# Layernorm, linear projection and decayed neighbour aggregation with a residual add

A Trainium2 kernel in Tile, and a series of changes to it. Each change is traced through the code, then its result is given.

The kernel transposes and normalises `x` on PE, ACT, DVE and Pool, projects it with `weight`, and keeps the result in `hr` as two float32r parts. It then walks 64 half-row tiles of `adj` in 16 units: each tile is converted to mask bytes, transposed on PE, and turned into neighbour ranks by triangular matmuls, and the ranks become powers of one half that weight the matmuls into one PSUM accumulator per group of 512 rows. A small Python model of the five engines picks an order of tasks from `needs`, ranks, hold times and the counted places of the pools. Tasks are emitted in that order, each of PE, DVE, ACT and Pool is pinned to it by `add_manual_dep`, and Tile supplies the semaphores and slots. Gaps on PE before the first `spread` are filled with `warm` matmuls into the unused tile `none`.

## The reference

~~~python
import numpy as np
import jax
import jax.numpy as jnp
def _softmax(x, axis=-1):
    return jax.nn.softmax(x, axis=axis)
def _gelu(x):
    return jax.nn.gelu(x, approximate=True)
def _silu(x):
    return jax.nn.silu(x)
def _sigmoid(x):
    return jax.nn.sigmoid(x)
def _layernorm(x, axis=-1, eps=1e-5):
    m = jnp.mean(x, axis=axis, keepdims=True)
    v = jnp.var(x, axis=axis, keepdims=True)
    return (x - m) / jnp.sqrt(v + eps)
def _scatter_add(tgt, idx, src, axis=0):
    return tgt.at[idx].add(src)
def _segment_sum(src, seg, n):
    return jax.ops.segment_sum(src, seg, n)
kernel_name = 'mk_adj_preln_d1_adj_64_b566e2'
def setup_inputs(seed: int = 0):
    np.random.seed(seed)
    _w = jnp.asarray
    def _rec_inputs():
        import jax
        import jax.numpy as jnp
        _gk = jax.random.key(seed)
        x = -9.806e-05 + 1 * jax.random.normal(jax.random.fold_in(_gk, 1), (4096, 64), jnp.float32)
        _w = (1.0 + jnp.arange(4096, dtype=jnp.float32)) ** -0.5
        _w = _w / _w.mean()
        _pij = jnp.clip(0.00390625 * _w[:, None] * _w[None, :], 0.0, 1.0)
        _a = jax.random.uniform(jax.random.fold_in(_gk, 2), (4096, 4096)) < _pij
        _af = _a.astype(jnp.float32)
        adj = _af
        return x, adj
    x, adj = _rec_inputs()
    def _L0_gnn_setup():
        import jax, jax.numpy as jnp
        import numpy as np
        N, D_IN, D_OUT = (8192, 64, 64)
        MAX_NEIGH = 100
        DECAY = 0.5
        key = jax.random.key(seed)
        k1, k2, k3, k4 = jax.random.split(key, 4)
        stdv = 1.0 / np.sqrt(D_OUT)
        inputs = {'input': jax.random.normal(k1, (N, D_IN), dtype=jnp.float32), 'adj': jax.random.randint(k2, (N, N), 0, 2).astype(jnp.float32), 'weight': jax.random.uniform(k3, (D_IN, D_OUT), minval=-stdv, maxval=stdv, dtype=jnp.float32), 'bias': jax.random.uniform(k4, (D_OUT,), minval=-stdv, maxval=stdv, dtype=jnp.float32)}
        return inputs
    _L0_gnn_all = _L0_gnn_setup()
    _L0_gnn_in = {k: v for k, v in _L0_gnn_all.items() if k in ('weight', 'bias', )}
    del _L0_gnn_all
    return {
        "x": x,
        "adj": adj,
        "L0_gnn_weight": _L0_gnn_in["weight"],
        "L0_gnn_bias": _L0_gnn_in["bias"],
    }
def reference(x, adj, L0_gnn_weight, L0_gnn_bias):
    import jax
    import jax.numpy as jnp
    def _L0_gnn_ref(input, adj, weight, bias):
        import jax, jax.numpy as jnp
        import numpy as np
        N, D_IN, D_OUT = (8192, 64, 64)
        MAX_NEIGH = 100
        DECAY = 0.5
        support = input @ weight
        mask = (adj != 0).astype(support.dtype)
        rank = jnp.cumsum(mask, axis=1)
        deg = rank[:, -1:]
        k = jnp.minimum(deg, float(MAX_NEIGH))
        pos = rank - (deg - k)
        w = mask * jnp.where(pos > 0, DECAY ** (k - pos), 0.0)
        out = w @ support + bias
        return out
    h = jnp.maximum(_layernorm(x, axis=-1), 0.0)
    x = x + _L0_gnn_ref(h, adj, L0_gnn_weight, L0_gnn_bias)
    return x
~~~

## The kernel

This version passes the check below.

~~~python
from contextlib import ExitStack
import concourse.bass as bass
import concourse.tile as tile
from concourse import mybir
from concourse.masks import make_identity
from concourse._compat import with_exitstack
F32 = mybir.dt.float32
F32R = mybir.dt.float32r
BF16 = mybir.dt.bfloat16
F16 = mybir.dt.float16
I8 = mybir.dt.int8
I32 = mybir.dt.int32
U32 = mybir.dt.uint32
U8 = mybir.dt.uint8
AF = mybir.ActivationFunctionType
ALU = mybir.AluOpType
AX = mybir.AxisListType
PE_E, DVE_E, ACT_E, POOL_E = (nc_engine for nc_engine in (
    mybir.EngineType.PE, mybir.EngineType.DVE, mybir.EngineType.Activation, mybir.EngineType.Pool))
MAX_NEIGH = 100
EPS = 1e-5
OFF = 104
SUB = 32
UNIT = 2.0 ** -9
LN2 = 0.6931471805599453
@with_exitstack
def kernel_body(
    ctx: ExitStack,
    tc: tile.TileContext,
    x: bass.AP,
    adj: bass.AP,
    weight: bass.AP,
    bias: bass.AP,
    out: bass.AP,
):
    nc = tc.nc
    P = 128
    N, D = x.shape
    B = N // P
    E = 4
    H = 2
    HB = B // H
    CB = HB // E
    RT = N // P
    HT = RT // H
    TG = 4
    W = TG * P
    G = RT // TG
    UNITS = [(g, c * P * E, n) for g in range(G) for c, n in ((4, 4), (0, 4))]
    U = len(UNITS)
    UT = [(u, tt) for u in range(U) for tt in range(TG)]
    NT = len(UT)
    POS = [sum(UNITS[v][2] for v, _ in UT[:n]) // 2 for n in range(NT + 1)]
    NP = 2 * CB
    QUICK = (U - 1, 0), (U - 1, 4)
    PARTED = 5, 6, 7
    NA = 8
    NV = 5
    NB = 2
    const = ctx.enter_context(tc.tile_pool(name="const", bufs=1))
    setup = ctx.enter_context(tc.tile_pool(name="setup", bufs=1))
    apool = ctx.enter_context(tc.tile_pool(name="apool", bufs=NA))
    bpool = ctx.enter_context(tc.tile_pool(name="bpool", bufs=6))
    mpool = ctx.enter_context(tc.tile_pool(name="mpool", bufs=3))
    wpool = ctx.enter_context(tc.tile_pool(name="wpool", bufs=NP + 4))
    dpool = ctx.enter_context(tc.tile_pool(name="dpool", bufs=2))
    bhpool = ctx.enter_context(tc.tile_pool(name="bhpool", bufs=3))
    opool = ctx.enter_context(tc.tile_pool(name="opool", bufs=1))
    ps_t = ctx.enter_context(tc.tile_pool(name="ps_t", bufs=NB, space=bass.MemoryType.PSUM))
    ps_v = ctx.enter_context(tc.tile_pool(name="ps_v", bufs=NV, space=bass.MemoryType.PSUM))
    ps_a = ctx.enter_context(tc.tile_pool(name="ps_a", bufs=1, space=bass.MemoryType.PSUM))
    adj_v = adj.rearrange("(r p t) n -> p r t n", r=H, t=HT)
    out_v = out.rearrange("(r p t) d -> p r t d", r=H, t=HT)
    tiles = {}
    xt = mpool.tile([P, CB, W, 2], F16, name="mt").rearrange("p c i e -> p (c i e)").bitcast(F32)
    xr = const.tile([P, H, HT, D], F32, name="xr")
    xr_v = x.rearrange("(r p t) d -> p r t d", r=H, t=HT)
    def load(n):
        u, tt = UT[n]
        g, c0, cb = UNITS[u]
        t = g * TG + tt
        tiles[n] = apool.tile([P, N // H], F32, tag="a_sb", name="a_sb")
        nc.sync.dma_start(tiles[n][:, :cb * E * P], adj_v[:, t // HT, t % HT, c0:c0 + cb * E * P])
    def fetch(r):
        nc.sync.dma_start(xr[:, r, :, :], xr_v[:, r, :, :])
    w2 = setup.tile([P, H, D], F32, name="w2")
    bias_sb = const.tile([P, 1], F32, name="bias_sb")
    def load_rest():
        nc.sync.dma_start(bias_sb[:D], bias.rearrange("(d o) -> d o", o=1))
    junk = setup.tile([P, 2 * P], BF16, name="junk")
    nc.vector.memset(junk, 0.0)
    nc.vector.memset(w2, 0.0)
    nc.vector.memset(bias_sb, 0.0)
    for h in range(H):
        nc.scalar.dma_start(w2[h * D:(h + 1) * D, h, :], weight)
    pi = setup.tile([P, 6], I32, name="pi")
    nc.gpsimd.iota(pi[:, 0:1], pattern=[[0, 1]], base=0, channel_multiplier=1)
    bits = setup.tile([P, 5], I32, name="bits")
    for i, b in enumerate((4, 96, 3, 31, 24)):
        nc.gpsimd.memset(bits[:, i:i + 1], b)
    thr, later, excess = {}, {}, {}
    for cb in sorted({cb for g, c0, cb in UNITS}):
        thr[cb] = setup.tile([P, 4, SUB], F32, name=f"thr{cb}")
        later[cb] = const.tile([P, 2, P], F16, name=f"later{cb}")
        excess[cb] = const.tile([P, 1], F32, name=f"excess{cb}")
        nc.gpsimd.memset(thr[cb], 4096.0)
        nc.gpsimd.iota(thr[cb][:, :, 4:4 + 4 * cb].rearrange("p j (a f c) -> p j a f c", f=2, c=4),
                       pattern=[[1, 4]] + [[32, 2]] * (cb == CB) + [[16, 2], [4, 4]], base=0, channel_multiplier=0,
                       allow_small_or_imprecise_dtypes=True)
        nc.gpsimd.memset(thr[cb][:, :, 0:1], -1.0)
    idx = setup.tile([P, 2, 4, SUB], F32, name="idx")
    nc.gpsimd.iota(idx, pattern=[[8, 2], [1, 4], [0, SUB]], base=4, channel_multiplier=0, allow_small_or_imprecise_dtypes=True)
    base = 257 * OFF + 1088 * (OFF - SUB + 1)
    fours = setup.tile([P, 2, 4], F32, name="fours")
    nc.gpsimd.iota(fours[:, 0, :], pattern=[[1, 4]], base=20, channel_multiplier=0, allow_small_or_imprecise_dtypes=True)
    for i, c in enumerate((1088 * UNIT, 2.0 ** 23 * UNIT, base * UNIT // 1, base * UNIT % 1)):
        nc.gpsimd.memset(fours[:, 1, i:i + 1], c)
    lane = setup.tile([P, 4, SUB], F32, name="lane")
    nc.gpsimd.iota(lane, pattern=[[0, 4], [1, SUB]], base=0, channel_multiplier=0, allow_small_or_imprecise_dtypes=True)
    ident = const.tile([P, P], F32, name="ident")
    make_identity(nc, ident)
    less = setup.tile([P, H, D], F32, name="less")
    nc.vector.memset(less, 0.0)
    ones = setup.tile([P, H], F32, name="ones")
    nc.vector.memset(ones, 0.0)
    for h in range(H):
        nc.vector.memset(ones[h * D:(h + 1) * D, h:h + 1], 1.0)
    for h in range(H):
        q = slice(h * D, (h + 1) * D)
        nc.vector.tensor_scalar(less[q, h, :], ident[q, q], -1.0 / D, None, op0=ALU.add)
    tri = const.tile([P, P], F16, name="tri")
    nc.gpsimd.memset(tri, 1.0)
    nc.gpsimd.affine_select(out=tri, in_=tri, compare_op=ALU.is_gt, fill=0.0, base=0,
                            pattern=[[-1, P]], channel_multiplier=1)
    nc.gpsimd.affine_select(out=tri.rearrange("p (b l) -> p b l", l=SUB), in_=tri.rearrange("p (b l) -> p b l", l=SUB),
                            compare_op=ALU.is_ge, fill=0.0, base=SUB - 1, pattern=[[SUB, 4], [0, SUB]], channel_multiplier=-1)
    nc.gpsimd.affine_select(out=tri, in_=tri, compare_op=ALU.not_equal, fill=-float(OFF), base=0,
                            pattern=[[-1, P]], channel_multiplier=1)
    band = const.tile([P, 2 * SUB - 4], F16, name="band")
    nc.gpsimd.memset(band, 0.0)
    for q in range(4):
        nc.gpsimd.memset(band[q * SUB:(q + 1) * SUB, SUB - 4 + q:SUB - 3 + q], 1.0)
    over = setup.tile([P, 1], F16, name="over")
    nc.gpsimd.memset(over, 136.0)
    floor = const.tile([P, 1], F32, name="floor")
    nc.gpsimd.memset(floor, -38.0 * LN2)
    pf = setup.tile([P, 6], F32, name="pf")
    row = pf[:, 4:5]
    where = const.tile([P, 2, P], F16, name="where")
    one = setup.tile([P, 1], F32, name="one")
    used = setup.tile([P, 2], F32, name="used")
    def order_of(cb):
        sub = setup.tile([P, 2], F32, name=f"sub{cb}")
        nc.vector.scalar_tensor_tensor(sub[:, 0:1], pf[:, 1:2], 8.0 if cb == CB else 2.0, pf[:, 3:4], op0=ALU.mult, op1=ALU.add)
        nc.vector.scalar_tensor_tensor(sub[:, 0:1], pf[:, 2:3], 0.125, sub[:, 0:1], op0=ALU.mult, op1=ALU.add)
        nc.vector.tensor_scalar(sub[:, 1:2], sub[:, 0:1], 16.0, None, op0=ALU.add)
        nc.vector.memset(sub[:1, 0:1], 4000.0)
        for f in range(2):
            nc.vector.tensor_scalar(later[cb][:, f, :], thr[cb].rearrange("p j r -> p (j r)"), sub[:, f:f + 1], used[:, f:f + 1],
                                    op0=ALU.is_lt, op1=ALU.mult)
    def constants(n):
        if n == 0:
            nc.vector.tensor_tensor(pi[:, 1:], pi[:, 0:1].to_broadcast([P, 5]), bits, op=ALU.bitwise_and)
            nc.vector.tensor_copy(pf, pi)
            nc.vector.tensor_scalar(used, pf[:, 5:6].to_broadcast([P, 2]), 8.0, None, op0=ALU.is_equal)
            nc.vector.memset(used[:1, 0:1], 1.0)
            nc.vector.tensor_scalar(one, row, 20.0, -1.0, op0=ALU.is_ge, op1=ALU.mult)
        elif n == 1:
            col = setup.tile([P, 5], F32, name="col")
            nc.vector.scalar_tensor_tensor(col[:, :4], fours[:, 0, :], row, fours[:, 1, :], op0=ALU.is_equal, op1=ALU.mult)
            nc.vector.reduce_sum(col[:, 4:5], col[:, 1:4], axis=AX.X)
            fixed = setup.tile([P, 4, SUB], F32, name="fixed")
            nc.vector.tensor_scalar(fixed, lane, col[:, 0:1], col[:, 4:5], op0=ALU.mult, op1=ALU.add)
            row4 = setup.tile([P, 1], F32, name="row4")
            nc.vector.tensor_scalar(row4, row, -4.0, None, op0=ALU.add)
            pick = setup.tile([P, 2, P], F32, name="pick")
            idx_v = idx.rearrange("p a j l -> p a (j l)")
            nc.vector.tensor_scalar(pick, idx_v, row, 2.0 ** -8, op0=ALU.is_equal, op1=ALU.mult)
            nc.vector.scalar_tensor_tensor(pick, idx_v, row4, pick, op0=ALU.is_equal, op1=ALU.add)
            nc.vector.scalar_tensor_tensor(where, pick, 256 * UNIT,
                                           fixed.rearrange("p j l -> p (j l)").unsqueeze(1).to_broadcast([P, 2, P]),
                                           op0=ALU.mult, op1=ALU.add)
    hr = const.tile([P, B, 2, D], F32R, name="hr")
    xs = setup.tile([P, B, D], F32, name="xs")
    sq = xs.rearrange("p (b s) d -> p b (s d)", s=2)
    rx = setup.tile([P, HB, P], F32, name="rx")
    none = ps_a.tile([P, W], F32, tag="acc", name="none")
    def warm(n):
        for i in range(n):
            nc.tensor.matmul(none[:, :2 * P], junk[:, :P], junk, start=True, stop=True)
    pxs, sqs, ns = {}, {}, {}
    def turn(h, t0):
        pv = pxs[h, t0] = ps_v.tile([P, P, 4], F32, tag="v", name="px")
        for t in range(4):
            nc.tensor.transpose(pv[:D, :, t], xr[:, h, t0 + t, :], ident)
    def turned(h, t0):
        to = xt.rearrange("d (p t) -> d p t", t=HT)[h * D:(h + 1) * D, :, t0:t0 + 4]
        nc.scalar.activation(to, pxs.pop((h, t0))[:D], AF.Copy)
    def center(n):
        pxs[n] = ps_v.tile([P, W], F32, tag="v", name="pc")
        nc.tensor.matmul(pxs[n], less.rearrange("p h d -> p (h d)"), xt[:, n * W:(n + 1) * W], start=True, stop=True)
    def groups(of, n):
        return of[:, 4 * n:4 * n + 4, :].rearrange("p j (c l) -> p c j l", l=SUB)
    def square(n):
        nc.scalar.activation(groups(sq, n), pxs[n].rearrange("p (c j l) -> p c j l", c=4, j=4), AF.Square, scale=D ** -0.5)
    def relu(n):
        nc.scalar.activation(groups(rx, n), pxs.pop(n).rearrange("p (c j l) -> p c j l", c=4, j=4), AF.Relu)
    def spread(n):
        if n == 0:
            pxs["var"] = ps_a.tile([P, W], F32, tag="acc", name="pd")
        for b in range(4 * n, 4 * n + 4):
            nc.tensor.matmul(pxs["var"][:, H * b:H * (b + 1)], sq[:, b, :], ones, start=True, stop=True)
    def root():
        var, ns["y"], ns["t"] = (setup.tile([P, HB, H], F32, name=n) for n in ("var", "y", "t"))
        nc.vector.tensor_scalar(var, pxs.pop("var")[:, :HB * H].rearrange("p (b h) -> p b h", h=H), EPS, 2.0 ** -76, op0=ALU.add, op1=ALU.mult)
        nc.vector.tensor_scalar(ns["y"].bitcast(I32), var.bitcast(I32), 1, None, op0=ALU.logical_shift_right)
        nc.vector.tensor_scalar(ns["y"].bitcast(I32), ns["y"].bitcast(I32), -1.0, 1597463007.0, op0=ALU.mult, op1=ALU.add)
        ns["v"] = var
    def power():
        y, t, v = ns["y"], ns["t"], ns["v"]
        nc.gpsimd.tensor_scalar(v, v, -0.5, None, op0=ALU.mult)
        for i in range(3):
            nc.gpsimd.tensor_tensor(t, y, y, op=ALU.mult)
            nc.gpsimd.tensor_tensor(t, t, v, op=ALU.mult)
            nc.gpsimd.tensor_scalar(t, t, 1.5, None, op0=ALU.add)
            nc.gpsimd.tensor_tensor(y, y, t, op=ALU.mult)
    def support(n):
        pp = pxs["s", n] = ps_v.tile([P, 4, H, D], F32, tag="v", name="pp")
        for b in range(4):
            nc.tensor.matmul(pp[:, b, :, :], rx[:, 4 * n + b, :], w2.rearrange("p h d -> p (h d)"), start=True, stop=True)
    def scale(n):
        nc.vector.tensor_mul(xs.rearrange("p (h b) d -> p b h d", h=H)[:, 4 * n:4 * n + 4, :, :], pxs.pop(("s", n)),
                             ns["y"][:, 4 * n:4 * n + 4, :].unsqueeze(3).to_broadcast([P, 4, H, D]))
    def piece(h, i):
        return slice(h * HB + i * HB // 2, h * HB + (i + 1) * HB // 2)
    def first(h, i):
        nc.scalar.activation(hr[:, piece(h, i), 0, :], xs[:, piece(h, i), :], AF.Copy)
    def second(h, i):
        nc.vector.tensor_sub(hr[:, piece(h, i), 1, :], xs[:, piece(h, i), :], hr[:, piece(h, i), 0, :].bitcast(F32))
    def count(cb):
        r = SUB * cb
        px = pxs["count", cb] = ps_v.tile([P, W], F32, tag="v", name="pn")
        nc.tensor.matmul(px[:, :1], later[cb][:r, 1, :], over[:r], start=True, stop=True)
    def counted(cb):
        nc.vector.tensor_scalar(excess[cb], pxs.pop(("count", cb))[:, :1], one, None, op0=ALU.add)
    low, codes, masks, words, wts, accs, tots, pts, sums8, behind, vs, signed = {}, {}, {}, {}, {}, {}, {}, {}, {}, {}, {}, (4, 5)
    def convert(n):
        cb = UNITS[UT[n][0]][2]
        m8 = bpool.tile([P, CB * P, E], U8, name="m8")
        m_v, a_v = m8[:, :cb * P, :], tiles.pop(n)[:, :cb * P * E]
        if cb == CB:
            m_v, a_v = m_v.rearrange("p q e -> p e q"), a_v.rearrange("p (e q) -> p e q", e=E)
        else:
            m_v, a_v = m_v.rearrange("p q (a f) -> p a f q", f=2), a_v.rearrange("p (f a q) -> p a f q", f=2, a=2)
        if n in signed:
            nc.scalar.activation(m_v.bitcast(I8), a_v, AF.Sign)
        else:
            nc.vector.tensor_scalar(m_v, a_v, 0.0, 64.0, op0=ALU.not_equal, op1=ALU.add)
        words[n] = m8
    def transpose(n, c0, c1):
        u, tt = UT[n]
        if tt == 0 and c0 == 0:
            masks[u] = mpool.tile([P, CB, W, 2], F16, name="mt")
        if c0 == 0:
            pts[n] = ps_t.tile([P, CB, P], F32, tag="t", name="pt")
        m32 = words[n].rearrange("p q e -> p (q e)").bitcast(F32)
        for c in range(c0, c1):
            nc.tensor.transpose(pts[n][:, c, :], m32[:, c * P:(c + 1) * P], ident)
    def settle(n):
        u, tt = UT[n]
        cb = UNITS[u][2]
        mw = masks[u].rearrange("p c i e -> p c (i e)").bitcast(U32)[:, :cb, tt * P:(tt + 1) * P]
        pt = pts.pop(n).bitcast(U32)[:, :cb, :]
        words.pop(n)
        if n in signed:
            nc.vector.tensor_scalar(mw, pt, 0x01010101, 0x40404040, op0=ALU.bitwise_and, op1=ALU.bitwise_or)
        else:
            nc.vector.tensor_copy(mw, pt)
    def totals(u):
        tot = pts[u, "n"] = ps_t.tile([P, W], F32, tag="t", name="tot")
        for a in range(2):
            for c in range(UNITS[u][2]):
                nc.tensor.matmul(tot[SUB * c:SUB * (c + 1), :], band[:, SUB - 12 - 4 * a:2 * SUB - 12 - 4 * a],
                                 masks[u][:, c, :, a], start=(a == 0), stop=(a == 1), skip_group_check=True)
    def bytes_of(u, f):
        r = SUB * UNITS[u][2]
        if u not in sums8:
            sums8[u] = dpool.tile([P, 2, W], F16, name="sums8")
        return sums8[u][:r, f, :], pts[u, "n"][:r].bitcast(U8).rearrange("p (i f) -> p f i", f=4)[:, 1 + f, :]
    def split(u):
        nc.scalar.activation(*bytes_of(u, 0), AF.Copy)
    def divide(u):
        nc.vector.tensor_copy(*bytes_of(u, 1))
    def halved(u):
        pts.pop((u, "n"))
    def carry(u):
        nc.gpsimd.tensor_copy(sums8[u][:1, 0, :], behind[u - 1][:1, :])
    def suffix(u):
        cb = UNITS[u][2]
        r = SUB * cb
        sums = sums8.pop(u)
        px = pts[u, "s"] = ps_t.tile([P, W], F32, tag="t", name="ps")
        for f in range(2):
            nc.tensor.matmul(px, later[cb][:r, f, :], sums[:r, f, :], start=(f == 0), stop=(f == 1))
    def clamp(u):
        behind[u] = bhpool.tile([P, W], F16, name="behind")
        nc.vector.tensor_scalar(behind[u], pts.pop((u, "s")), excess[UNITS[u][2]], float(MAX_NEIGH), op0=ALU.subtract, op1=ALU.min)
    def place(u, a):
        for j in range(4):
            v = vs[u, 4 * a + j] = ps_v.tile([P, W], F32, tag="v", name="v")
            q = slice(SUB * j, SUB * (j + 1))
            nc.tensor.matmul(v, where[q, a, :], behind[u][q, :], start=True, stop=False, skip_group_check=True)
        for c in range(4):
            for j in range(4):
                q = slice(SUB * j, SUB * (j + 1))
                m = masks[u][q, c, :, a] if UNITS[u][2] == CB else masks[u][q, c % 2, :, c // 2]
                nc.tensor.matmul(vs[u, 4 * a + j][SUB * c:SUB * (c + 1), :], tri[q, q], m, start=False, stop=True,
                                 skip_group_check=True)
    def weigh(u, k, part=None):
        r = slice(0, W) if part is None else slice(part * W // 2, (part + 1) * W // 2)
        if not part:
            wts[u, k] = wpool.tile([P, 2, W], F32R, name="wk")
        v = vs[u, k] if part == 0 else vs.pop((u, k))
        nc.scalar.activation(wts[u, k][:, :, r], v.bitcast(U8).rearrange("p (i f) -> p f i", f=4)[:, :2, r], AF.Exp, scale=-LN2, bias=floor)
    def encode(u, k):
        both = apool.tile([P, N // H], F32, tag="a_sb", name="code")
        codes[u, k] = both.rearrange("p (n f i) -> p n f i", n=2, f=2)
        nc.vector.tensor_scalar(codes[u, k][:, 0].bitcast(I32), vs.pop((u, k)).bitcast(U8).rearrange("p (i f) -> p f i", f=4)[:, :2, :],
                                -2.0 ** 23, -100 * 2.0 ** 23, op0=ALU.mult, op1=ALU.max)
    def cut(u, k):
        nc.vector.tensor_scalar(codes[u, k][:, 1].bitcast(I32), codes[u, k][:, 0].bitcast(I32), 100 * 2.0 ** 23, None, op0=ALU.add)
    def take(u, k):
        wts[u, k] = wpool.tile([P, 2, W], F32R, name="wk")
        nc.vector.tensor_copy(wts[u, k], codes.pop((u, k))[:, 1])
    def lower(u, k):
        if not low:
            both = apool.tile([P, N // H], F32R, tag="a_sb", name="low").rearrange("p (n s e d) -> p n s e d", s=2, e=2, d=D)
            low.update((uk, both[:, i]) for i, uk in enumerate(QUICK))
        for s in range(2):
            nc.gpsimd.tensor_scalar(low[u, k][:, s, :, :], hr[:, block(u, k) + 4 * s, :, :].bitcast(F32), 2.0 ** -11, None, op0=ALU.mult)
    def block(u, k):
        return UNITS[u][1] // P + k // 4 * 8 + k % 4
    def aggregate(u, k, part=None):
        g, c0, cb = UNITS[u]
        if k == 0 and c0 + cb * E * P == N:
            accs[g] = ps_a.tile([P, W], F32, tag="acc", name="acc")
        wk = wts[u, k] if part == 0 else wts.pop((u, k))
        r = slice(0, W) if part is None else slice(part * W // 2, (part + 1) * W // 2)
        for s in range(2):
            parts = low[u, k][:, s, :, :] if (u, k) in QUICK else hr[:, block(u, k) + 4 * s, :, :]
            nc.tensor.matmul(accs[g][:, r], parts.rearrange("p s d -> p (s d)"), wk[:, s, r],
                             start=(k == s == 0 and c0 + cb * E * P == N), stop=(c0 == 0 and (k, s) == (2 * cb - 1, 1)), skip_group_check=True)
    sums = {}
    def drain(g, part=None):
        w = W if part is None else W // 2
        sums[g, part] = opool.tile([P, w if part == 1 else W], F32, name="acc_part" if part == 1 else "acc_sb")
        r = slice((part or 0) * w, (part or 0) * w + w)
        if part == 1:
            nc.vector.tensor_scalar(sums[g, part], accs[g][:, r], bias_sb, None, op0=ALU.add)
        else:
            nc.scalar.activation(sums[g, part][:, :w], accs[g][:, r], AF.Identity, bias=bias_sb)
    def turn_back(g, part=None):
        if ("o", g) not in pts:
            pts["o", g] = ps_t.tile([P, TG, 2, D], F32, tag="t", name="po")
        n = TG if part is None else TG // 2
        for tt in range(n):
            nc.tensor.transpose(pts["o", g][:, (part or 0) * n + tt, :, :].rearrange("p s d -> p (s d)"),
                                sums[g, part][:, tt * P:(tt + 1) * P], ident)
    def finish(g, part=None):
        r = slice(0, TG) if part is None else slice(part * TG // 2, (part + 1) * TG // 2)
        t = slice(g * TG % HT + r.start, g * TG % HT + r.stop)
        o = xr[:, g * TG // HT, t, :]
        nc.vector.tensor_add(o, pts["o", g][:, r, 0, :], o)
        nc.vector.tensor_add(o, pts["o", g][:, r, 1, :], o)
        if part is not None:
            (nc.sync if part else nc.scalar).dma_start(out_v[:, g * TG // HT, t, :], o)
    def store(r):
        n = HT - TG if r else HT
        nc.sync.dma_start(out_v[:, r, :n, :], xr[:, r, :n, :])
    tasks, kinds, rounds = {}, {}, {}
    def task(f, args, engine, rank, hold, lag, needs, pool=None):
        kind = engine, f.__name__
        tasks[f.__name__, *args] = f, args, engine, rank, hold, lag, needs, pool
        kinds.setdefault(kind, []).append((f.__name__, *args))
    PE, DVE, ACT, POOL, SP = range(5)
    for r in range(H):
        task(fetch, (r,), SP, -1, 0, 0, [])
    for n in range(NT):
        slot = ("convert", n - NA) if n >= NA else None
        task(load, (n,), SP, n, 0, 0, [slot])
    task(load_rest, (), SP, NA, 0, 0, [("load", NA - 1)])
    for h in (0, 1):
        for t0 in range(0, HT, 4):
            task(turn, (h, t0), PE, -16, 430, 680, [("fetch", h)], ("v", ("turned", h, t0)))
            task(turned, (h, t0), ACT, -16, 480, 640, [("turn", h, t0)])
    for n in range(4):
        task(center, (n,), PE, -11, 860, 1060, [("turned", 1, HT - 4)], ("v", ("relu", n)))
        task(square, (n,), ACT, -16, 490, 640, [("center", n)])
        task(relu, (n,), ACT, -15, 490, 640, [("square", n)])
    supports = [2, 3, 0, 1] if UNITS[0][2] < CB else [0, 1, 2, 3]
    for n in range(4):
        task(spread, (n,), PE, -14, 850, 1050, [("square", n)])
    for i, n in enumerate(supports):
        task(support, (n,), PE, -3.5, 890, 1090, [("relu", n), ("power",)], ("v", ("scale", n)))
        task(scale, (n,), DVE, -20 + 2 * i, 610, 730, [("support", n), ("power",)])
    task(root, (), DVE, -13, 480, 600, [("spread", 3)])
    task(power, (), POOL, -13, 2600, 2700, [("root",)])
    task(constants, (0,), DVE, -20, 800, 850, [])
    task(constants, (1,), DVE, -14, 1700, 1750, [])
    for cb in sorted({cb for g, c0, cb in UNITS}, key=lambda cb: cb != UNITS[0][2]):
        task(order_of, (cb,), DVE, -20, 1000, 1050, [("constants", 0)])
        task(count, (cb,), PE, -9, 120, 300, [("order_of", cb)], ("v", ("counted", cb)))
        task(counted, (cb,), DVE, -9, 160, 250, [("count", cb)])
    pieces = sorted(range(4), key=lambda i: next(u for u, (g, c0, cb) in enumerate(UNITS) if c0 // P <= 8 * i < c0 // P + 4 * cb))
    for n, i in enumerate(pieces):
        task(first, (i // 2, i % 2), ACT, 1 + 4 * n, 520, 650, [("scale", i % 2 * 2 + 1), ("support", supports[-1])])
        task(second, (i // 2, i % 2), DVE, -2 + 4 * n, 610, 740, [("first", i // 2, i % 2)])
    for n, (u, tt) in enumerate(UT):
        at, cb = POS[n], UNITS[u][2]
        full, on_act = cb == CB, n in signed
        task(convert, (n,), ACT if on_act else DVE, at - 17, (2370 if full else 1250) if on_act else 1280 if full else 680,
             (2550 if full else 1430) if on_act else 1450 if full else 850, [("load", n)], ("b", ("transpose", n, cb - 2, cb)))
        for c in range(0, cb, 2):
            task(transpose, (n, c, c + 2), PE, at - 13 + c // 2, 220, 450,
                 [("convert", n)] + ([("place", u - 3, UNITS[u - 3][2] // 2 - 1)] if u > 2 else [("center", 3)] if u == 2 else []), None if c else ("t", ("settle", n)))
        task(settle, (n,), DVE, at - 18, 610 if full else 340, 730 if full else 460, [("transpose", n, cb - 2, cb)])
    for u, (g, c0, cb) in enumerate(UNITS):
        at, full, head = POS[u * TG], cb == CB, c0 + cb * E * P == N
        task(totals, (u,), PE, at - 3, 660 if full else 560, 880 if full else 780, [("settle", u * TG + tt) for tt in range(TG)], ("t", ("halved", u)))
        task(split, (u,), ACT, at - 2.5, 560, 690, [("totals", u)])
        task(divide, (u,), DVE, at - 2.5, 600, 720, [("totals", u)])
        task(halved, (u,), POOL, at - 40, 0, 0, [("split", u), ("divide", u)])
        if not head:
            task(carry, (u,), POOL, at - 2.5, 750, 850, [("split", u), ("clamp", u - 1)])
        task(suffix, (u,), PE, at - 3.5, 450, 670, [("split" if head else "carry", u), ("divide", u)], ("t", ("clamp", u)))
        task(clamp, (u,), DVE, at - 6, 640, 760, [("suffix", u), ("counted", cb)])
        for k in range(2 * cb):
            due = at + k
            if k % 4 == 0:
                task(place, (u, k // 4), PE, due, 800, 920, [("clamp", u), ("constants", 1)], ("v", *(("encode" if (u, k + j) in QUICK else "weigh", u, k + j, *((1,) if u == U - 1 and k + j in PARTED else ())) for j in range(4))))
            if u == U - 1 and k in PARTED:
                continue
            weighs = "weigh"
            piece_of = block(u, k) // (HB // 2)
            if (u, k) in QUICK:
                weighs = "take"
                task(encode, (u, k), DVE, due - 8, 1150, 1270, [("place", u, k // 4), ("convert", NT - 2)])
                task(cut, (u, k), DVE, due - 8, 650, 770, [("encode", u, k)])
                task(take, (u, k), DVE, due - 8, 650, 770, [("cut", u, k)], ("w", ("aggregate", u, k)))
                task(lower, (u, k), POOL, due - 8, 1200, 1300, [("second", piece_of // 2, piece_of % 2), ("convert", NT - 3)])
            else:
                task(weigh, (u, k), ACT, due + 2.5, 1000, 1130, [("place", u, k // 4)], ("w", ("aggregate", u, k)))
            task(aggregate, (u, k), PE, due + 14, 480, 720, [(weighs, u, k), ("lower", u, k) if (u, k) in QUICK else None, ("second", piece_of // 2, piece_of % 2)] +
                 ([("drain", g - 1)] if g and head and k == 0 else []))
        for part in range(2 if u == U - 1 else 0):
            for k in PARTED:
                due = at + k + part
                task(weigh, (u, k, part), ACT, due + 2.5, 520, 650, [("place", u, k // 4)], None if part else ("w", ("aggregate", u, k, 1)))
                task(aggregate, (u, k, part), PE, due + 14, 260, 500, [("weigh", u, k, part)])
        if c0 == 0:
            at = POS[(u + 1) * TG]
            if u < U - 1:
                task(drain, (g,), ACT, at, 560, 620, [("aggregate", u, 2 * cb - 1)] + ([("turn_back", g - 1)] if g else []))
                task(turn_back, (g,), PE, at + 5, 440, 660, [("drain", g)], ("t", ("finish", g)))
                task(finish, (g,), DVE, at + 2, 820, 880, [("turn_back", g)])
            else:
                for part in range(2):
                    task(drain, (g, part), DVE if part else ACT, at, 300, 350, [("aggregate", u, PARTED[-1], part)])
                    task(turn_back, (g, part), PE, at + 5, 220, 440, [("drain", g, part)])
                    task(finish, (g, part), DVE, at + 5, 400, 460, [("turn_back", g, part)])
    for r in range(H):
        task(store, (r,), SP, 1000, 0, 0, [("finish", (r + 1) * G // H - 1 - r), ("load", NT - 1)])
    places = {"v": NV, "t": NB, "b": 6, "w": NP + 4}
    ready = {None: 0}
    free = [1200, 3400, 4000, 5500, 800]
    wait = 60, 150, 600, 60, 0
    landed, taken, order = 0, {p: [] for p in places}, []
    while kinds:
        heads = []
        for kind, keys in kinds.items():
            f, args, engine, rank, hold, lag, needs, pool = tasks[keys[0]]
            if pool:
                needs = needs + (taken[pool[0]] + list(pool[1:]))[:-places[pool[0]]][-len(pool) + 1:]
            if all(r in ready for r in needs):
                heads.append((max([free[engine]] + [ready[r] for r in needs]), rank, engine, kind))
        soon, _, engine, _ = min(heads)
        _, at, kind = min((rank, at, kind) for at, rank, e, kind in heads if e == engine and at <= soon + wait[engine])
        key = kinds[kind].pop(0)
        if not kinds[kind]:
            del kinds[kind]
        f, args, _, _, hold, lag, _, pool = tasks[key]
        if pool:
            taken[pool[0]] += pool[1:]
        if f in (load, fetch):
            lag = max(landed - at, 2450) + (1280 if f is fetch else 620 * UNITS[UT[args[0]][0]][2])
            lag += 1400 if key == ("load", 6) else 0
            landed = at + lag
        ready[key] = at + lag + 60
        free[engine] = at + hold
        order.append((at, len(order), f, args))
    end = 1200
    for at, _, f, args in sorted(order, key=lambda o: o[:2]):
        if f in (turn, spread, support, count, transpose, totals, suffix, place, aggregate):
            if end is not None and at - end > 700:
                warm(int(at - end) // 215)
            end = None if f is spread or end is None else at + tasks[f.__name__, *args][4]
        f(*args)
    last = {}
    for i in nc.cur_bb.bb.instructions:
        if i.engine in (PE_E, DVE_E, ACT_E, POOL_E):
            if i.engine in last:
                tc.add_manual_dep(i, last[i.engine], mybir.DependencyInfo(
                    mybir.DependencyClass.NoSync, mybir.DependencyReason.DATA), reason="program order")
            last[i.engine] = i.name
_INS = ['x', 'adj', 'L0_gnn_weight', 'L0_gnn_bias']
_OUTS = [((4096, 64), 'float32')]
def kernel(**inputs):
    import numpy as _np
    import concourse.bacc as _bacc
    import concourse.tile as _tile
    from concourse import mybir as _mybir
    from concourse.bass_utils import run_bass_kernel_spmd as _run
    nc = _bacc.Bacc("TRN2", target_bir_lowering=False, num_devices=1)
    arrays, args = {}, []
    for name in _INS:
        a = _np.ascontiguousarray(inputs[name])
        arrays[f"in_{name}_dram"] = a
        args.append(nc.dram_tensor(f"in_{name}_dram", a.shape, _mybir.dt.from_np(a.dtype), kind="ExternalInput").ap())
    for i, (shape, dtype) in enumerate(_OUTS):
        dt = _mybir.dt.from_np(_np.dtype(dtype))
        args.append(nc.dram_tensor(f"out_{i}_dram", shape, dt, kind="ExternalOutput").ap())
    with _tile.TileContext(nc) as tc:
        kernel_body(tc, *args)
    r = _run(nc, [arrays], core_ids=[0])
    got = tuple(r.results[0][f"out_{i}_dram"] for i in range(len(_OUTS)))
    return got[0]
~~~

## The check

Each version is built for the chip and then run in the instruction-level simulator with its race detector on. The run must end, and the outputs must be finite and agree with the reference within bounds. A version can fail by a data race (a PSUM bank conflict among them), a semaphore race, a deadlock, NaN or inf, wrong values, a read of memory that it has not written, or a refusal by the build. The simulator fills memory that was never written with NaN and refuses most reads of bytes that still belong to an earlier tile. Tile gives a tile its slot at its first write; tiles of one tag take their slots in the order in which the code first writes them, while other ready work may be reordered; a deadlock over slots is found when the kernel is built.

## Change 1, to the kernel above

~~~diff
--- before.py
+++ after.py
@@ -399,9 +399,9 @@
         task(relu, (n,), ACT, -15, 490, 640, [("square", n)])
     supports = [2, 3, 0, 1] if UNITS[0][2] < CB else [0, 1, 2, 3]
     for n in range(4):
-        task(spread, (n,), PE, -14, 850, 1050, [("square", n)])
+        task(spread, (n,), PE, -14, 850, 1050, [("square", n)], None if n else ("v", ("root",)))
     for i, n in enumerate(supports):
-        task(support, (n,), PE, -3.5, 890, 1090, [("relu", n), ("power",)], ("v", ("scale", n)))
+        task(support, (n,), PE, -3.5, 890, 1090, [("relu", n)], ("v", ("scale", n)))
         task(scale, (n,), DVE, -20 + 2 * i, 610, 730, [("support", n), ("power",)])
     task(root, (), DVE, -13, 480, 600, [("spread", 3)])
     task(power, (), POOL, -13, 2600, 2700, [("root",)])
@@ -422,7 +422,7 @@
              (2550 if full else 1430) if on_act else 1450 if full else 850, [("load", n)], ("b", ("transpose", n, cb - 2, cb)))
         for c in range(0, cb, 2):
             task(transpose, (n, c, c + 2), PE, at - 13 + c // 2, 220, 450,
-                 [("convert", n)] + ([("place", u - 3, UNITS[u - 3][2] // 2 - 1)] if u > 2 else [("center", 3)] if u == 2 else []), None if c else ("t", ("settle", n)))
+                 [("convert", n)] + ([("place", u - 3, UNITS[u - 3][2] // 2 - 1)] if u > 2 else []), None if c else ("t", ("settle", n)))
         task(settle, (n,), DVE, at - 18, 610 if full else 340, 730 if full else 460, [("transpose", n, cb - 2, cb)])
     for u, (g, c0, cb) in enumerate(UNITS):
         at, full, head = POS[u * TG], cb == CB, c0 + cb * E * P == N
~~~

The change lets `support` run without waiting for `power`, drops the `("center", 3)` need from the transposes of unit 2, and charges `spread(0)` a modelled "v" place until `root`. Two things are to be checked: whether `center(3)` has read `xt` before `masks[2]` needs its `mt` slot, and whether `ps_v` slots held by `pp` tiles until `scale` leave an order that reaches `root`.

A task that takes a "v" place is picked only when the release five entries back in `taken["v"]` is in `ready`. All four `center` tasks need just `("turned", 1, HT - 4)` and a place, at rank -11. `support` has rank -3.5 and needs `relu`, so every `center` is emitted before the first `support`. At most 13 entries precede `center(3)`: eight turns, `count`, three centers and `spread(0)`. Five back from it is a turn or `count`, and neither is released by `root`. `spread(1)` to `spread(3)` take no "v" place and write `pd` in `ps_a`. They therefore reach `root`, then `power` and `scale`, and the four `pp` tiles fill four of five banks.

`mpool` has three slots: `xt`, `masks[0]`, `masks[1]`. `masks[2]` is first written by `settle(8)`, after the transposes of tile 8, which have ranks 3 and 4 and need `load(8)`, modelled to land after 28000. `center(3)` is ready long before that and is emitted first. The Trainium skill's TensorE page states that matmuls complete in program order, so `xt` is fully read by then.

Verdict: it passes the check.

Result: the version passed the check.

## Change 2, to the kernel above

~~~diff
--- before.py
+++ after.py
@@ -52,7 +52,7 @@
     NT = len(UT)
     POS = [sum(UNITS[v][2] for v, _ in UT[:n]) // 2 for n in range(NT + 1)]
     NP = 2 * CB
-    QUICK = (U - 1, 0), (U - 1, 4)
+    QUICK = (U - 2, 4), (U - 1, 0), (U - 1, 4)
     PARTED = 5, 6, 7
     NA = 8
     NV = 5
@@ -324,20 +324,18 @@
         nc.scalar.activation(wts[u, k][:, :, r], v.bitcast(U8).rearrange("p (i f) -> p f i", f=4)[:, :2, r], AF.Exp, scale=-LN2, bias=floor)
     def encode(u, k):
         both = apool.tile([P, N // H], F32, tag="a_sb", name="code")
-        codes[u, k] = both.rearrange("p (n f i) -> p n f i", n=2, f=2)
-        nc.vector.tensor_scalar(codes[u, k][:, 0].bitcast(I32), vs.pop((u, k)).bitcast(U8).rearrange("p (i f) -> p f i", f=4)[:, :2, :],
-                                -2.0 ** 23, -100 * 2.0 ** 23, op0=ALU.mult, op1=ALU.max)
-    def cut(u, k):
-        nc.vector.tensor_scalar(codes[u, k][:, 1].bitcast(I32), codes[u, k][:, 0].bitcast(I32), 100 * 2.0 ** 23, None, op0=ALU.add)
+        codes[u, k] = both[:, :2 * W].rearrange("p (f i) -> p f i", f=2)
+        nc.vector.tensor_scalar(codes[u, k].bitcast(I32), vs.pop((u, k)).bitcast(U8).rearrange("p (i f) -> p f i", f=4)[:, :2, :],
+                                156.0, -2.0 ** 23, op0=ALU.add, op1=ALU.mult)
     def take(u, k):
         wts[u, k] = wpool.tile([P, 2, W], F32R, name="wk")
-        nc.vector.tensor_copy(wts[u, k], codes.pop((u, k))[:, 1])
+        nc.vector.tensor_copy(wts[u, k], codes.pop((u, k)))
     def lower(u, k):
         if not low:
             both = apool.tile([P, N // H], F32R, tag="a_sb", name="low").rearrange("p (n s e d) -> p n s e d", s=2, e=2, d=D)
             low.update((uk, both[:, i]) for i, uk in enumerate(QUICK))
         for s in range(2):
-            nc.gpsimd.tensor_scalar(low[u, k][:, s, :, :], hr[:, block(u, k) + 4 * s, :, :].bitcast(F32), 2.0 ** -11, None, op0=ALU.mult)
+            nc.gpsimd.tensor_scalar(low[u, k][:, s, :, :], hr[:, block(u, k) + 4 * s, :, :].bitcast(F32), -2.0 ** -11, None, op0=ALU.mult)
     def block(u, k):
         return UNITS[u][1] // P + k // 4 * 8 + k % 4
     def aggregate(u, k, part=None):
@@ -350,6 +348,8 @@
             parts = low[u, k][:, s, :, :] if (u, k) in QUICK else hr[:, block(u, k) + 4 * s, :, :]
             nc.tensor.matmul(accs[g][:, r], parts.rearrange("p s d -> p (s d)"), wk[:, s, r],
                              start=(k == s == 0 and c0 + cb * E * P == N), stop=(c0 == 0 and (k, s) == (2 * cb - 1, 1)), skip_group_check=True)
+    def gather(u, k):
+        aggregate(u, k)
     sums = {}
     def drain(g, part=None):
         w = W if part is None else W // 2
@@ -428,7 +428,7 @@
         at, full, head = POS[u * TG], cb == CB, c0 + cb * E * P == N
         task(totals, (u,), PE, at - 3, 660 if full else 560, 880 if full else 780, [("settle", u * TG + tt) for tt in range(TG)], ("t", ("halved", u)))
         task(split, (u,), ACT, at - 2.5, 560, 690, [("totals", u)])
-        task(divide, (u,), DVE, at - 2.5, 600, 720, [("totals", u)])
+        task(divide, (u,), DVE, at - 2.5, 610, 730, [("split", u)])
         task(halved, (u,), POOL, at - 40, 0, 0, [("split", u), ("divide", u)])
         if not head:
             task(carry, (u,), POOL, at - 2.5, 750, 850, [("split", u), ("clamp", u - 1)])
@@ -444,18 +444,17 @@
             piece_of = block(u, k) // (HB // 2)
             if (u, k) in QUICK:
                 weighs = "take"
-                task(encode, (u, k), DVE, due - 8, 1150, 1270, [("place", u, k // 4), ("convert", NT - 2)])
-                task(cut, (u, k), DVE, due - 8, 650, 770, [("encode", u, k)])
-                task(take, (u, k), DVE, due - 8, 650, 770, [("cut", u, k)], ("w", ("aggregate", u, k)))
+                task(encode, (u, k), DVE, due - 8, 1160, 1300, [("place", u, k // 4), ("convert", NT - 2)])
+                task(take, (u, k), DVE, due - 8, 690, 820, [("encode", u, k)], ("w", ("gather", u, k)))
                 task(lower, (u, k), POOL, due - 8, 1200, 1300, [("second", piece_of // 2, piece_of % 2), ("convert", NT - 3)])
             else:
                 task(weigh, (u, k), ACT, due + 2.5, 1000, 1130, [("place", u, k // 4)], ("w", ("aggregate", u, k)))
-            task(aggregate, (u, k), PE, due + 14, 480, 720, [(weighs, u, k), ("lower", u, k) if (u, k) in QUICK else None, ("second", piece_of // 2, piece_of % 2)] +
+            task(gather if (u, k) in QUICK else aggregate, (u, k), PE, due + 14, 480, 720, [(weighs, u, k), ("lower", u, k) if (u, k) in QUICK else None, ("second", piece_of // 2, piece_of % 2)] +
                  ([("drain", g - 1)] if g and head and k == 0 else []))
         for part in range(2 if u == U - 1 else 0):
             for k in PARTED:
                 due = at + k + part
-                task(weigh, (u, k, part), ACT, due + 2.5, 520, 650, [("place", u, k // 4)], None if part else ("w", ("aggregate", u, k, 1)))
+                task(weigh, (u, k, part), ACT, due + 2.5, 570, 700, [("place", u, k // 4)], None if part else ("w", ("aggregate", u, k, 1)))
                 task(aggregate, (u, k, part), PE, due + 14, 260, 500, [("weigh", u, k, part)])
         if c0 == 0:
             at = POS[(u + 1) * TG]
@@ -465,7 +464,7 @@
                 task(finish, (g,), DVE, at + 2, 820, 880, [("turn_back", g)])
             else:
                 for part in range(2):
-                    task(drain, (g, part), DVE if part else ACT, at, 300, 350, [("aggregate", u, PARTED[-1], part)])
+                    task(drain, (g, part), DVE if part else ACT, at, 420, 500, [("aggregate", u, PARTED[-1], part), *(("gather", *uk) for uk in QUICK), ("drain", g, 0) if part else None])
                     task(turn_back, (g, part), PE, at + 5, 220, 440, [("drain", g, part)])
                     task(finish, (g, part), DVE, at + 5, 400, 460, [("turn_back", g, part)])
     for r in range(H):
@@ -502,8 +501,8 @@
     for at, _, f, args in sorted(order, key=lambda o: o[:2]):
         if f in (turn, spread, support, count, transpose, totals, suffix, place, aggregate):
             if end is not None and at - end > 700:
-                warm(int(at - end) // 215)
-            end = None if f is spread or end is None else at + tasks[f.__name__, *args][4]
+                warm(int(at - end) // 430)
+            end = None if f is aggregate or end is None else at + tasks[f.__name__, *args][4]
         f(*args)
     last = {}
     for i in nc.cur_bb.bb.instructions:
~~~

The change adds a third `QUICK` block, folds `cut` into a negated `encode`, schedules `QUICK` aggregates as `gather`, and makes `warm` stop at `aggregate` rather than `spread`, with fewer matmuls. Two things are to be checked: whether `encode` and `low` together give 2^-(38+v), and zero from v = 100 up, and whether every write of `none` precedes the first write of `pd` in their shared `acc` slot.

For a byte v up to 99, `encode` stores `(v + 156) * -2.0 ** 23`, whose int32 bits are (356 - v) · 2^23: sign set, exponent field 100 - v, hence -2^-(27+v). `low` carries `-2.0 ** -11`, so the product is 2^-(38+v). At v = 100 the integer is -2^31, the bits of -0.0. Values matter only once the kernel builds.

`ps_a` has `bufs=1`. `turn(0, 0)` starts at 4590 against `end = 1200`, so `warm` writes `none` and takes the slot. With `center(0)` at T, `spread(0)` is ready at T + 1120 + 700. Three holds of 860 put `center(3)` at T + 2580 or later, where rank -14 beats -11. `spread(3)` needs `center(3)`, and `center` is missing from the tuple that updates `end`, so its 860 counts as a gap above 700 and `warm` writes `none` again. Only `aggregate` now clears `end`, and it depends on `spread(3)`.

On PE, `spread(0)` waits for the slot of `none`, and `none` keeps it until a write that stands behind `spread(0)`. PE stops, tasks that free `a_sb` slots stand behind it, and the loads exhaust all eight.

Verdict: it deadlocks.

Result: the version deadlocked.

~~~text
DeadlockException: Deadlock detected!
Tile pd_284 (needed by I-285, InstMatmult from kernel.py::212) is waiting for a slot of tag 'acc' of pool 'ps_a' (bufs=1); all of that tag's slots are held by none_162.
Tile a_sb_387 (needed by I-388, InstDMACopy from kernel.py::83) is waiting for a slot of tag 'a_sb' (without tag= or offset=, a tile's tag is its name) of pool 'apool' (bufs=8); all of that tag's slots are held by a_sb_173, a_sb_175, a_sb_177, a_sb_179, a_sb_266, a_sb_296, a_sb_310, a_sb_340.
If the tiles on a line above must be live at the same time, raise bufs= for their tag or give some of them another tag.
  line 531, in kernel: with _tile.TileContext(nc) as tc:
~~~

## Change 3, to the kernel above

This one passes the check and is taken as given; some later changes start from it.

~~~diff
--- before.py
+++ after.py
@@ -52,7 +52,7 @@
     NT = len(UT)
     POS = [sum(UNITS[v][2] for v, _ in UT[:n]) // 2 for n in range(NT + 1)]
     NP = 2 * CB
-    QUICK = (U - 1, 0), (U - 1, 4)
+    QUICK = (U - 2, 4), (U - 1, 0), (U - 1, 4)
     PARTED = 5, 6, 7
     NA = 8
     NV = 5
@@ -324,20 +324,18 @@
         nc.scalar.activation(wts[u, k][:, :, r], v.bitcast(U8).rearrange("p (i f) -> p f i", f=4)[:, :2, r], AF.Exp, scale=-LN2, bias=floor)
     def encode(u, k):
         both = apool.tile([P, N // H], F32, tag="a_sb", name="code")
-        codes[u, k] = both.rearrange("p (n f i) -> p n f i", n=2, f=2)
-        nc.vector.tensor_scalar(codes[u, k][:, 0].bitcast(I32), vs.pop((u, k)).bitcast(U8).rearrange("p (i f) -> p f i", f=4)[:, :2, :],
-                                -2.0 ** 23, -100 * 2.0 ** 23, op0=ALU.mult, op1=ALU.max)
-    def cut(u, k):
-        nc.vector.tensor_scalar(codes[u, k][:, 1].bitcast(I32), codes[u, k][:, 0].bitcast(I32), 100 * 2.0 ** 23, None, op0=ALU.add)
+        codes[u, k] = both[:, :2 * W].rearrange("p (f i) -> p f i", f=2)
+        nc.vector.tensor_scalar(codes[u, k].bitcast(I32), vs.pop((u, k)).bitcast(U8).rearrange("p (i f) -> p f i", f=4)[:, :2, :],
+                                156.0, -2.0 ** 23, op0=ALU.add, op1=ALU.mult)
     def take(u, k):
         wts[u, k] = wpool.tile([P, 2, W], F32R, name="wk")
-        nc.vector.tensor_copy(wts[u, k], codes.pop((u, k))[:, 1])
+        nc.vector.tensor_copy(wts[u, k], codes.pop((u, k)))
     def lower(u, k):
         if not low:
             both = apool.tile([P, N // H], F32R, tag="a_sb", name="low").rearrange("p (n s e d) -> p n s e d", s=2, e=2, d=D)
             low.update((uk, both[:, i]) for i, uk in enumerate(QUICK))
         for s in range(2):
-            nc.gpsimd.tensor_scalar(low[u, k][:, s, :, :], hr[:, block(u, k) + 4 * s, :, :].bitcast(F32), 2.0 ** -11, None, op0=ALU.mult)
+            nc.gpsimd.tensor_scalar(low[u, k][:, s, :, :], hr[:, block(u, k) + 4 * s, :, :].bitcast(F32), -2.0 ** -11, None, op0=ALU.mult)
     def block(u, k):
         return UNITS[u][1] // P + k // 4 * 8 + k % 4
     def aggregate(u, k, part=None):
@@ -350,6 +348,8 @@
             parts = low[u, k][:, s, :, :] if (u, k) in QUICK else hr[:, block(u, k) + 4 * s, :, :]
             nc.tensor.matmul(accs[g][:, r], parts.rearrange("p s d -> p (s d)"), wk[:, s, r],
                              start=(k == s == 0 and c0 + cb * E * P == N), stop=(c0 == 0 and (k, s) == (2 * cb - 1, 1)), skip_group_check=True)
+    def gather(u, k):
+        aggregate(u, k)
     sums = {}
     def drain(g, part=None):
         w = W if part is None else W // 2
@@ -428,7 +428,7 @@
         at, full, head = POS[u * TG], cb == CB, c0 + cb * E * P == N
         task(totals, (u,), PE, at - 3, 660 if full else 560, 880 if full else 780, [("settle", u * TG + tt) for tt in range(TG)], ("t", ("halved", u)))
         task(split, (u,), ACT, at - 2.5, 560, 690, [("totals", u)])
-        task(divide, (u,), DVE, at - 2.5, 600, 720, [("totals", u)])
+        task(divide, (u,), DVE, at - 2.5, 610, 730, [("split", u)])
         task(halved, (u,), POOL, at - 40, 0, 0, [("split", u), ("divide", u)])
         if not head:
             task(carry, (u,), POOL, at - 2.5, 750, 850, [("split", u), ("clamp", u - 1)])
@@ -444,18 +444,17 @@
             piece_of = block(u, k) // (HB // 2)
             if (u, k) in QUICK:
                 weighs = "take"
-                task(encode, (u, k), DVE, due - 8, 1150, 1270, [("place", u, k // 4), ("convert", NT - 2)])
-                task(cut, (u, k), DVE, due - 8, 650, 770, [("encode", u, k)])
-                task(take, (u, k), DVE, due - 8, 650, 770, [("cut", u, k)], ("w", ("aggregate", u, k)))
+                task(encode, (u, k), DVE, due - 8, 1160, 1300, [("place", u, k // 4), ("convert", NT - 2)])
+                task(take, (u, k), DVE, due - 8, 690, 820, [("encode", u, k)], ("w", ("gather", u, k)))
                 task(lower, (u, k), POOL, due - 8, 1200, 1300, [("second", piece_of // 2, piece_of % 2), ("convert", NT - 3)])
             else:
                 task(weigh, (u, k), ACT, due + 2.5, 1000, 1130, [("place", u, k // 4)], ("w", ("aggregate", u, k)))
-            task(aggregate, (u, k), PE, due + 14, 480, 720, [(weighs, u, k), ("lower", u, k) if (u, k) in QUICK else None, ("second", piece_of // 2, piece_of % 2)] +
+            task(gather if (u, k) in QUICK else aggregate, (u, k), PE, due + 14, 480, 720, [(weighs, u, k), ("lower", u, k) if (u, k) in QUICK else None, ("second", piece_of // 2, piece_of % 2)] +
                  ([("drain", g - 1)] if g and head and k == 0 else []))
         for part in range(2 if u == U - 1 else 0):
             for k in PARTED:
                 due = at + k + part
-                task(weigh, (u, k, part), ACT, due + 2.5, 520, 650, [("place", u, k // 4)], None if part else ("w", ("aggregate", u, k, 1)))
+                task(weigh, (u, k, part), ACT, due + 2.5, 570, 700, [("place", u, k // 4)], None if part else ("w", ("aggregate", u, k, 1)))
                 task(aggregate, (u, k, part), PE, due + 14, 260, 500, [("weigh", u, k, part)])
         if c0 == 0:
             at = POS[(u + 1) * TG]
@@ -465,7 +464,7 @@
                 task(finish, (g,), DVE, at + 2, 820, 880, [("turn_back", g)])
             else:
                 for part in range(2):
-                    task(drain, (g, part), DVE if part else ACT, at, 300, 350, [("aggregate", u, PARTED[-1], part)])
+                    task(drain, (g, part), DVE if part else ACT, at, 420, 500, [("aggregate", u, PARTED[-1], part), *(("gather", *uk) for uk in QUICK), ("drain", g, 0) if part else None])
                     task(turn_back, (g, part), PE, at + 5, 220, 440, [("drain", g, part)])
                     task(finish, (g, part), DVE, at + 5, 400, 460, [("turn_back", g, part)])
     for r in range(H):
@@ -493,7 +492,7 @@
             taken[pool[0]] += pool[1:]
         if f in (load, fetch):
             lag = max(landed - at, 2450) + (1280 if f is fetch else 620 * UNITS[UT[args[0]][0]][2])
-            lag += 1400 if key == ("load", 6) else 0
+            lag += 1400 if key in (("load", 6), ("load", 54)) else 0
             landed = at + lag
         ready[key] = at + lag + 60
         free[engine] = at + hold
~~~

## Change 4, on top of change 3

~~~diff
--- before.py
+++ after.py
@@ -87,7 +87,7 @@
     bias_sb = const.tile([P, 1], F32, name="bias_sb")
     def load_rest():
         nc.sync.dma_start(bias_sb[:D], bias.rearrange("(d o) -> d o", o=1))
-    junk = setup.tile([P, 2 * P], BF16, name="junk")
+    junk = setup.tile([P, W], BF16, name="junk")
     nc.vector.memset(junk, 0.0)
     nc.vector.memset(w2, 0.0)
     nc.vector.memset(bias_sb, 0.0)
@@ -187,7 +187,7 @@
     none = ps_a.tile([P, W], F32, tag="acc", name="none")
     def warm(n):
         for i in range(n):
-            nc.tensor.matmul(none[:, :2 * P], junk[:, :P], junk, start=True, stop=True)
+            nc.tensor.matmul(none, junk[:, :P], junk, start=True, stop=True)
     pxs, sqs, ns = {}, {}, {}
     def turn(h, t0):
         pv = pxs[h, t0] = ps_v.tile([P, P, 4], F32, tag="v", name="px")
~~~

The change widens `junk` to `W` columns and makes each `warm` matmul write all of `none` rather than its first `2 * P` columns. Two things are to be checked: whether the SBUF pools still fit with the larger `junk` in `setup`, and whether every full-width write of `none` comes before `spread(0)` first writes `pd` in the single `acc` slot.

`junk` grows from 512 to 1024 bytes per partition. The large pools are `apool` at 8 × 8192, `wpool` at 12 × 4096, `mpool` at 3 × 8192 and `bpool` at 6 × 2048. With `const`, `setup` and the small pools, the version it starts from uses about 210,600 bytes. The Trainium skill's SBUF page gives about 208 KiB usable, 212,992 bytes, so 512 more fit. The operands agree too: `none` is `[P, W]` in float32, one 2 KiB bank, `junk` has the same 512 columns, and `memset` writes all of it.

`warm` is called only while `end is not None`, before `f(*args)`. The line `end = None if f is spread or end is None` clears `end` at the first `spread`, and it stays cleared. Tasks of one kind keep their order, so that first one is `spread(0)`, which creates `pd`. Every write of `none` thus stands earlier on PE, whose program order is pinned. No line reads `none`, so after its last matmul the single `acc` slot is free and `pd` takes it. The width of those matmuls changes no task's place in the order.

Verdict: it passes the check.

Result: the version passed the check.

## Change 5, on top of change 3

~~~diff
--- before.py
+++ after.py
@@ -399,9 +399,9 @@
         task(relu, (n,), ACT, -15, 490, 640, [("square", n)])
     supports = [2, 3, 0, 1] if UNITS[0][2] < CB else [0, 1, 2, 3]
     for n in range(4):
-        task(spread, (n,), PE, -14, 850, 1050, [("square", n)])
+        task(spread, (n,), PE, -14, 850, 1050, [("square", n)], None if n else ("v", ("root",)))
     for i, n in enumerate(supports):
-        task(support, (n,), PE, -3.5, 890, 1090, [("relu", n), ("power",)], ("v", ("scale", n)))
+        task(support, (n,), PE, -3.5, 890, 1090, [("relu", n)], ("v", ("scale", n)))
         task(scale, (n,), DVE, -20 + 2 * i, 610, 730, [("support", n), ("power",)])
     task(root, (), DVE, -13, 480, 600, [("spread", 3)])
     task(power, (), POOL, -13, 2600, 2700, [("root",)])
@@ -422,7 +422,7 @@
              (2550 if full else 1430) if on_act else 1450 if full else 850, [("load", n)], ("b", ("transpose", n, cb - 2, cb)))
         for c in range(0, cb, 2):
             task(transpose, (n, c, c + 2), PE, at - 13 + c // 2, 220, 450,
-                 [("convert", n)] + ([("place", u - 3, UNITS[u - 3][2] // 2 - 1)] if u > 2 else [("center", 3)] if u == 2 else []), None if c else ("t", ("settle", n)))
+                 [("convert", n)] + ([("place", u - 3, UNITS[u - 3][2] // 2 - 1)] if u > 2 else []), None if c else ("t", ("settle", n)))
         task(settle, (n,), DVE, at - 18, 610 if full else 340, 730 if full else 460, [("transpose", n, cb - 2, cb)])
     for u, (g, c0, cb) in enumerate(UNITS):
         at, full, head = POS[u * TG], cb == CB, c0 + cb * E * P == N
~~~

The change removes `power` from the needs of `support` and `("center", 3)` from those of unit 2's transposes, and gives `spread(0)` a modelled "v" place released by `root`. Two things are to be checked: whether four `pp` tiles waiting in `ps_v` for `scale` leave every task before `root` able to proceed, and whether `xt` is fully read before `settle` first writes `masks[2]`.

`support(n)` needs `relu(n)` and a "v" place, at rank -3.5; `center` has rank -11, and its only other need is `("turned", 1, HT - 4)`. Any moment that offers the first `support` a place offers it to a remaining `center` first, so all four centers are emitted ahead of the supports. `center(3)` has at most 13 entries before it (eight turns, `count`, three centers, `spread(0)`), and the entry five back is a turn or `count`, released by `turned` or `counted`. `square` and `relu` take no place. `spread(1)` to `spread(3)` write `pd` in `ps_a`, outside `ps_v`. `root` therefore needs nothing that a `pp` tile holds, and the `support` whose fifth entry back is `spread(0)` simply follows `root`. `power` and `scale` then release the `pp` tiles.

`xt`, `masks[0]` and `masks[1]` fill the three `mt` slots. `settle(8)` first writes `masks[2]`, and it needs transposes of ranks 3 and 4 on tile 8. `load(8)` is modelled to land nine loads of 2480, and a further 1400, after the fetches, while `center(3)` is ready once the fetched `x` is turned. PE's pinned order puts that last reader of `xt` first.

Verdict: it passes the check.

Result: the version passed the check.

## Change 6, to the kernel above

~~~diff
--- before.py
+++ after.py
@@ -473,7 +473,7 @@
     places = {"v": NV, "t": NB, "b": 6, "w": NP + 4}
     ready = {None: 0}
     free = [1200, 3400, 4000, 5500, 800]
-    wait = 60, 150, 600, 60, 0
+    wait = 400, 250, 250, 60, 0
     landed, taken, order = 0, {p: [] for p in places}, []
     while kinds:
         heads = []
@@ -502,8 +502,8 @@
     for at, _, f, args in sorted(order, key=lambda o: o[:2]):
         if f in (turn, spread, support, count, transpose, totals, suffix, place, aggregate):
             if end is not None and at - end > 700:
-                warm(int(at - end) // 215)
-            end = None if f is spread or end is None else at + tasks[f.__name__, *args][4]
+                warm(int(at - end) // 430)
+            end = None if f is aggregate or end is None else at + tasks[f.__name__, *args][4]
         f(*args)
     last = {}
     for i in nc.cur_bb.bb.instructions:
~~~

The change alters the scheduler's `wait` windows for PE, DVE and ACT, halves the `warm` count per gap, and lets `warm` continue past `spread` until the first `aggregate`. Two things are to be checked: whether the new engine orders let every reused `ps_v`, `ps_t` and `wpool` slot be released before its next writer, and whether no `warm` matmul writes `none` after `pd` claims the `acc` slot.

`wait` is read only in `at <= soon + wait[engine]`, a choice among `heads`. A task enters `heads` only if every need is in `ready`, including the release 5 places back for "v", 2 for "t" and 12 for "w". Any window therefore yields an order in which those releases precede the next writer.

`acc` has no such count. `ps_a` has `bufs=1`, and the gap of 3390 before `turn(0, 0)` makes `warm` write `none` first. With `center(0)` at T, `square(0)` runs at T + 1120 and `spread(0)` is ready at T + 1820. `center(2)` can start at T + 1720 or later; the window of 400 covers `spread(0)`, whose rank -14 beats -11. `center(2)` and `center(3)` thus follow `spread(0)` and precede `spread(3)`. `center` is not in the tuple that updates `end`, so each adds 860 to a gap: above 700, and `860 // 430` is 2. `end` is still set, because `aggregate` depends on `spread(3)`.

So `warm` writes `none` after `spread(0)` on PE. `pd` waits for the only slot, `none` holds it until that later write, and PE's pinned order keeps the write behind `spread(0)`. Loads then stall on `a_sb` as well.

Verdict: it deadlocks.

Result: the version deadlocked.

~~~text
DeadlockException: Deadlock detected!
Tile pd_285 (needed by I-286, InstMatmult from kernel.py::212) is waiting for a slot of tag 'acc' of pool 'ps_a' (bufs=1); all of that tag's slots are held by none_162.
Tile a_sb_386 (needed by I-387, InstDMACopy from kernel.py::83) is waiting for a slot of tag 'a_sb' (without tag= or offset=, a tile's tag is its name) of pool 'apool' (bufs=8); all of that tag's slots are held by a_sb_173, a_sb_175, a_sb_177, a_sb_179, a_sb_266, a_sb_298, a_sb_307, a_sb_337.
If the tiles on a line above must be live at the same time, raise bufs= for their tag or give some of them another tag.
  line 532, in kernel: with _tile.TileContext(nc) as tc:
~~~
